# A change to a kernel

A Trainium2 kernel in Tile for eight cores. Each change is traced through the code before it is run; then its result is given, and at the end why.

## The inputs

From the reference program:

~~~python
kernel_name = 'mk_decoder_preln_d1_seqx_r4_d85932'
~~~

The reference program's inputs, by name, type and shape, before any split over the cores:

~~~text
x: bfloat16 [4, 512, 256]
ctx_1024: bfloat16 [4, 64, 256]
L0_attn_query_proj: bfloat16 [16, 16, 256]
L0_attn_key_proj: bfloat16 [16, 16, 256]
L0_attn_value_proj: bfloat16 [16, 64, 256]
L0_attn_output_proj: bfloat16 [256, 16, 64]
L0_xattn_fm_w: bfloat16 [16, 16]
L0_xattn_fm_b: bfloat16 [16]
L0_xattn_fc_w: bfloat16 [256, 512]
L0_xattn_fc_b: bfloat16 [256]
L0_ffn_W_r: bfloat16 [256, 256]
L0_ffn_W_k: bfloat16 [256, 256]
L0_ffn_W_v: bfloat16 [256, 256]
L0_ffn_mu_r: bfloat16 [256]
L0_ffn_mu_k: bfloat16 [256]
~~~

## The kernel

This version passes the check below.

~~~python
import ml_dtypes
import numpy as np
import concourse.bass as bass
from concourse import mybir
from concourse.libnrt import (
    PhysicalAddress,
    get_dma_mask_from_physical,
    logical_to_physical_core_id,
)
F = mybir.ActivationFunctionType
A = mybir.AluOpType
X = mybir.AxisListType.X
BF = mybir.dt.bfloat16
F32 = mybir.dt.float32
HF = mybir.dt.float16
POOL = mybir.EngineType.Pool
B_WO, B_FC, B_WV, B_RK, NB = 0, 8, 12, 14, 22
def input_shard_spec():
    ab = ("core_a", "core_b")
    every = ("core_a", "core_b", "hbm")
    return {
        "x": (ab, None, None),
        "ctx_1024": (ab, None, None),
        "L0_attn_query_proj": (None, "hbm", None),
        "L0_attn_key_proj": ("hbm", None, None),
        "L0_attn_value_proj": ("hbm", None, None),
        "L0_attn_output_proj": (every, None, None),
        "L0_xattn_fc_w": (every, None),
        "L0_ffn_W_r": (every, None),
        "L0_ffn_W_k": (every, None),
        "L0_ffn_W_v": (every, None),
    }
def _peer(arm, rank):
    lg = arm.logical - arm.logical % 8 + rank
    phys = logical_to_physical_core_id(lg % 128, arm.node_id_4, trn_type="TRN2")
    return PhysicalAddress.from_phys(phys), get_dma_mask_from_physical(arm.pa.phys, phys)
def _consts():
    c = np.zeros((128, 128 + 128 + 8 + 4 + 1), np.float32)
    i = np.arange(128)
    c[i, i] = 1.0
    c[:, 128:256] = i[:, None] // 16 == i[None, :] // 16
    c[:, 256:264] = i[:, None] // 16 == np.arange(8)[None, :]
    c[:, 264:268] = ((i[:, None] // 16) % 4 == np.arange(4)[None, :]) / 16.0
    c[:, 268] = np.where(i < 64, 1.0, -1.0)
    sel = np.zeros((16, 1024), np.float32)
    for h in range(16):
        sel[h, 64 * h : 64 * h + 64] = -1.0
    return c.astype(ml_dtypes.bfloat16), sel.astype(ml_dtypes.bfloat16), np.eye(128, dtype=np.float16)
def kernel(tc, ins, outs):
    nc = tc.nc
    out = outs[0]
    cst_np, sel_np, idh_np = _consts()
    cst_d = nc.inline_tensor(cst_np, name="cst_tab")
    sel_d = nc.inline_tensor(sel_np, name="sel_tab")
    idh_d = nc.inline_tensor(idh_np, name="idh_tab")
    ALL = [list(range(8))]
    with (
        tc.sbuf_pool(name="w", bufs=1) as wp,
        tc.sbuf_pool(name="wk", bufs=2) as kp,
        tc.psum_pool(name="px", bufs=1) as px,
        tc.manual_schedule(),
    ):
        def T(shape, dt, name):
            return wp.tile(shape, dt, name=name)
        xn = T([128, 4, 256], BF, "xn")
        cst = T([128, 269], BF, "cst")
        idh_t = T([128, 128], HF, "idh")
        sel = T([16, 1024], BF, "sel")
        wqk = T([128, 2, 256], BF, "wqk")
        wv = T([128, 4, 256], BF, "wv")
        wn = T([32, NB * 128], HF, "wn")
        wrk = T([32, 2, 256], HF, "wrk")
        mub = T([32, 2, 256], HF, "mub")
        fmw = T([16, 16], BF, "fmw")
        fmb_c = T([16, 1], BF, "fmb_c")
        fmb_r = T([1, 16], BF, "fmb_r")
        fcb = T([1, 256], BF, "fcb")
        ctx2 = T([128, 256], BF, "ctx2")
        xw = T([128, 2, 256], BF, "xw")
        g = T([128, 8, 2, 256], BF, "g")
        win = [T([128, 2, 256], HF, f"win{i}") for i in range(4)]
        all_w = T([128, 8, NB * 32], HF, "all_w")
        mine = T([128, NB * 32], HF, "mine")
        hrecv = T([128, 2], HF, "hrecv")
        hsend = T([128, 2], HF, "hsend")
        eps = T([128, 1], F32, "eps")
        ones = T([1, 128], BF, "ones")
        dum = T([128, 1], F32, "dum")
        zer = T([128, 512], BF, "zer")
        xr = ins["x"][0].rearrange("(t p) d -> p t d", p=128)
        nc.sync.dma_start(out=xn[:, 0:2, :], in_=xr[:, 0:2, :])
        nc.scalar.dma_start(out=xn[:, 2:4, :], in_=xr[:, 2:4, :])
        nc.sync.dma_start(out=cst[:], in_=cst_d[:, :])
        nc.scalar.dma_start(out=wqk[:, 1, :], in_=ins["L0_attn_key_proj"].rearrange("h k d -> (h k) d"))
        nc.sync.dma_start(out=wqk[:, 0, :], in_=ins["L0_attn_query_proj"].rearrange("k h d -> h k d"))
        nc.sync.dma_start(out=idh_t[:], in_=idh_d[:, :])
        nc.sync.dma_start(
            out=wv[:],
            in_=ins["L0_attn_value_proj"].rearrange("h v d -> (h v) d").rearrange("(t p) d -> p t d", p=128),
        )
        nc.gpsimd.dma_start(out=wn[:, 0:1024], in_=ins["L0_attn_output_proj"].rearrange("d h v -> d (h v)"))
        nc.gpsimd.dma_start(out=wn[:, 1024:1536], in_=ins["L0_xattn_fc_w"][:, :])
        nc.gpsimd.dma_start(out=wrk[:, 0, :], in_=ins["L0_ffn_W_r"][:, :])
        nc.gpsimd.dma_start(out=wrk[:, 1, :], in_=ins["L0_ffn_W_k"][:, :])
        nc.gpsimd.dma_start(
            out=mub[:, 0, :], in_=ins["L0_ffn_mu_r"].rearrange("(o p) -> o p", o=1).broadcast_to([32, 256])
        )
        nc.gpsimd.dma_start(
            out=mub[:, 1, :], in_=ins["L0_ffn_mu_k"].rearrange("(o p) -> o p", o=1).broadcast_to([32, 256])
        )
        nc.gpsimd.dma_start(out=wn[:, 1536:1792], in_=ins["L0_ffn_W_v"][:, :])
        nc.sync.dma_start(out=ctx2[0:64, :], in_=ins["ctx_1024"][0])
        nc.sync.dma_start(out=ctx2[64:128, :], in_=ins["ctx_1024"][0])
        nc.sync.dma_start(out=fmw[:], in_=ins["L0_xattn_fm_w"][:, :])
        nc.sync.dma_start(out=fmb_c[:], in_=ins["L0_xattn_fm_b"].rearrange("(p o) -> p o", o=1))
        nc.sync.dma_start(out=fmb_r[:], in_=ins["L0_xattn_fm_b"].rearrange("(o p) -> o p", o=1))
        nc.sync.dma_start(out=fcb[:], in_=ins["L0_xattn_fc_b"].rearrange("(o p) -> o p", o=1))
        nc.sync.dma_start(out=sel[:], in_=sel_d[:, :])
        pid = nc.sync.partition_id()
        half = pid & 1
        nc.sync.dma_start(out=xw[:], in_=ins["x"][0, bass.ds(half * 256, 256), :].rearrange("(t p) d -> p t d", p=128))
        ident = cst[:, 0:128]
        idh = idh_t[:]
        bmask = cst[:, 128:256]
        mk4 = cst[:, 264:268]
        nc.vector.memset(zer[:].bitcast(F32), 0.0)
        nc.vector.memset(eps[:], 1e-5)
        neg1 = T([128, 4], F32, "neg1")
        nc.vector.memset(neg1[:], -1.0)
        nc.scalar.activation(dum[:], eps[:], F.Abs_reciprocal_sqrt)
        nc.vector.memset(hrecv[:], 0.0)
        nc.vector.memset(ones[:], 1.0)
        vs = T([128, 8, 4, 2, 64], HF, "vs")
        for hi in range(2):
            nc.vector.memset(vs[:, hi::2, :, 1 - hi, :].bitcast(F32), 0.0)
        VB = T([128, 8, 2, 33], BF, "VB")
        cc_cm = tc.collective(
            replica_groups=ALL,
            shared_outs=[g[:], hrecv[:], all_w[:]] + [w_[:] for w_ in win],
            sems=8,
        )
        cc = cc_cm.__enter__()
        ps_cm = tc.psum_pool(name="ps", bufs=1)
        pp = ps_cm.__enter__()
        def S(shape=(128, 2, 512), dt=F32, name="s"):
            return pp.tile(list(shape), dt, name=name, tag="s", bufs=3)
        def O(shape=(128, 512), dt=F32, name="o"):
            return px.tile(list(shape), dt, name=name, tag="o", bufs=1)
        def PX(shape=(128, 512), dt=F32, name="o"):
            return px.tile(list(shape), dt, name=name, tag="x", bufs=1)
        def warm(n, dst, cols=512):
            for _ in range(n):
                nc.tensor.matmul(dst, zer[:, 0:128], zer[:, 0:cols])
        wt = PX(name="wt")
        warm(7, wt[:])
        mv = T([128, 4, 2], F32, "mv")
        rs = T([128, 4], F32, "rs")
        xh = T([128, 4, 256], HF, "xh")
        bn = T([128, 4, 6], F32, "bn")
        wqkT = T([128, 2, 2, 128], HF, "wqkT")
        wvT = T([128, 2, 512], HF, "wvT")
        xT = T([128, 2, 512], HF, "xT")
        def stats(t):
            nc.vector.bn_stats(bn[:, t, :], xn[:, t, :])
        def aggr(t):
            nc.vector.bn_aggr(mv[:, t, :], bn[:, t, :])
            nc.scalar.activation(rs[:, t : t + 1], mv[:, t, 1:2], F.Abs_reciprocal_sqrt, bias=eps[:])
        tpx = [S((128, 2, 256), HF, f"tpx{i}") for i in range(2)]
        def apply(t):
            nc.vector.tensor_scalar(
                xh[:, t, :], xn[:, t, :], mv[:, t, 0:1], rs[:, t : t + 1], op0=A.subtract, op1=A.mult
            )
        def tr_h(t):
            for b in range(2):
                nc.tensor.transpose(
                    tpx[t // 2][:, b, 128 * (t % 2) : 128 * (t % 2) + 128], xh[:, t, 128 * b : 128 * b + 128], idh
                )
        tpw = O((128, 2, 2, 128), BF, "tpw")
        for i in (1, 0):
            for b in range(2):
                nc.tensor.transpose(tpw[:, i, b, :], wqk[:, i, 128 * b : 128 * b + 128], ident)
        stats(0)
        stats(1)
        aggr(0)
        stats(2)
        aggr(1)
        stats(3)
        apply(0)
        tr_h(0)
        warm(1, wt[:])
        aggr(2)
        apply(1)
        tr_h(1)
        aggr(3)
        nc.scalar.copy(wqkT[:], tpw[:])
        nc.scalar.activation(dum[:], rs[:, 3:4], F.Exp, scale=-1.0)
        apply(2)
        tr_h(2)
        apply(3)
        def hmask(h, n=512):
            return cst[:, 256 + h : 257 + h].broadcast_to([128, n])
        qT = T([128, 512], HF, "qT")
        kT = T([128, 512], HF, "kT")
        kM = [T([128, 512], HF, f"kM{i}") for i in range(8)]
        pq_ = PX(name="pq_")
        pk_ = [O((128, 256), F32, "pk0"), S((128, 256), F32, "pk1")]
        tpv = S((128, 2, 512), BF, "tpv")
        def proj(i, dst, hf):
            for b in range(2):
                nc.tensor.matmul(
                    dst, wqkT[:, i, b, :], xT[:, b, 256 * hf : 256 * hf + 256], start=b == 0, stop=b == 1
                )
        tr_h(3)
        warm(1, wt[:])
        nc.vector.tensor_copy(xT[:, :, 0:256], tpx[0][:])
        nc.vector.tensor_copy(xT[:, :, 256:512], tpx[1][:])
        proj(1, pk_[0][:], 0)
        proj(0, pq_[:, 0:256], 0)
        proj(0, pq_[:, 256:512], 1)
        proj(1, pk_[1][:], 1)
        for b in range(2):
            for r in range(4):
                nc.tensor.transpose(tpv[:, b, 128 * r : 128 * r + 128], wv[:, r, 128 * b : 128 * b + 128], ident)
        nc.vector.tensor_tensor(kM[0][:, 0:256], pk_[0][:], hmask(0, 256), op=A.mult)
        nc.vector.tensor_scalar(qT[:], pq_[:], 0.25, None, op0=A.mult)
        nc.vector.tensor_tensor(kM[0][:, 256:512], pk_[1][:], hmask(0, 256), op=A.mult)
        nc.vector.tensor_copy(wvT[:, 0, :], tpv[:, 0, :])
        for i in range(2):
            nc.scalar.copy(kT[:, 256 * i : 256 * i + 256], pk_[i][:])
        nc.scalar.copy(wvT[:, 1, :], tpv[:, 1, :])
        def emit_kM(h, parts=1):
            n = 512 // parts
            for i in range(parts):
                nc.gpsimd.tensor_tensor(kM[h][:, n * i : n * i + n], kT[:, n * i : n * i + n], hmask(h, n), op=A.mult)
        vN = T([128, 4, 8, 64], HF, "vN")
        def emit_v(t):
            vv = (PX if t % 2 else O)(name="vv")
            if t == 1:
                warm(2, vv[:])
            for b in range(2):
                nc.tensor.matmul(
                    vv[:], xT[:, b, 128 * t : 128 * t + 128], wvT[:, b, :], start=b == 0, stop=b == 1
                )
            dst = vN[:, t].rearrange("p h v -> p (h v)")
            (nc.vector.tensor_copy if t < 2 else nc.scalar.copy)(dst, vv[:])
        def wsl(blk):
            return all_w[:, :, 32 * blk : 32 * blk + 32]
        WK = T([128, 2, 2, 256], HF, "WK")
        def emit_w_fold():
            wab = wn[:, B_RK * 128 :].rearrange("p (a i c) -> p a i c", a=2, i=2)
            nc.gpsimd.tensor_tensor(wab[:, 0], wrk[:], mub[:], op=A.mult)
            nc.gpsimd.tensor_tensor(wab[:, 1], wrk[:], wab[:, 0], op=A.subtract)
            wvb = wn[:, B_WV * 128 : B_RK * 128]
            nc.gpsimd.tensor_scalar(wvb, wvb, 0.5, None, op0=A.mult)
        tws = {}
        def emit_w_pack0():
            tws["w"] = PX((128, NB, 32), HF, "tw")
            for j in range(NB):
                nc.tensor.transpose(tws["w"][:, j, :], wn[:, 128 * j : 128 * j + 128], idh[0:32, 0:32])
        def emit_w_pack1():
            nc.scalar.copy(mine[:], tws["w"][:].rearrange("p a b -> p (a b)"))
            cc.remote_dma_broadcast_einops(all_w[:], mine[:], remote_sem=cc.sems[7], repeat="R p f -> S p R f")
        def emit_w_land():
            cc.wait_inc(cc.sems[7], 16, acquire=[all_w[:]])
            for ab in range(2):
                for c in range(2):
                    nc.gpsimd.tensor_copy(
                        WK[:, ab, c, :].rearrange("p (r j) -> p r j", r=8), wsl(B_RK + 4 * ab + 2 + c)
                    )
        B2 = T([128, 2, 2, 64], HF, "B2")
        bcol = T([128, 1], F32, "bcol")
        sgn = T([128, 1], F32, "sgn")
        KB = T([128, 4, 4, 64], BF, "KB")
        ctxT = T([128, 2, 128], HF, "ctxT")
        KT = T([128, 4, 64], BF, "KT")
        R16 = T([16, 8, 16], BF, "R16")
        FM = T([16, 8, 16], BF, "FM")
        br = T([1, 16, 16], BF, "br")
        def emit_ctx0():
            nc.gpsimd.tensor_copy(sgn[:], cst[:, 268:269])
            nc.gpsimd.memset(VB[:], 0.0)
            nc.gpsimd.memset(VB[0:64, :, 0, 32:33], 1.0)
            nc.gpsimd.memset(VB[64:128, :, 1, 32:33], 1.0)
            nc.gpsimd.tensor_copy(R16[:], ident[0:16, 0:16].unsqueeze(1).broadcast_to([16, 8, 16]))
            nc.gpsimd.tensor_copy(FM[:], fmw[:].unsqueeze(1).broadcast_to([16, 8, 16]))
            nc.gpsimd.tensor_copy(br[:], fmb_r[:].unsqueeze(1).broadcast_to([1, 16, 16]))
        def emit_ctx_t0():
            tws["c"] = PX((128, 2, 128), BF, "tw")
            for b in range(2):
                nc.tensor.transpose(tws["c"][:, b, :], ctx2[:, 128 * b : 128 * b + 128], ident)
        def emit_ctx_t1():
            nc.vector.tensor_copy(ctxT[:], tws["c"][:])
        def emit_ctx_b0():
            pc = tws["b"] = PX((128, 256), F32, "pc")
            r16 = R16[:].rearrange("p a b -> p (a b)")
            nc.tensor.matmul(pc[:, 0:128], FM[:].rearrange("p a b -> p (a b)"), r16)
            nc.tensor.matmul(pc[:, 128:129], r16, fmb_c[:])
        def emit_ctx_b1():
            pc = tws["b"]
            for s in range(2):
                nc.vector.scalar_tensor_tensor(
                    B2[:, :, s, :], pc[:, 0:128].rearrange("p (g e) -> p g e", g=2), 1.0 - 2 * s,
                    bmask.rearrange("p (g e) -> p g e", g=2), op0=A.mult, op1=A.mult,
                )
            nc.vector.tensor_tensor(bcol[:], pc[:, 128:129], sgn[:], op=A.mult)
        zs = T([128, 512], F32, "zs")
        def emit_ctx_z0():
            zc = tws["z"] = PX((128, 512), F32, "zc")
            for gq in range(4):
                nc.tensor.matmul(
                    zc[:, 256 + 64 * gq : 320 + 64 * gq], B2[:, gq % 2].rearrange("p s e -> p (s e)"),
                    ctxT[:, gq // 2, 0:64],
                )
            for b in range(2):
                zb = zc[:, 128 * b : 128 * b + 128]
                nc.tensor.matmul(zb, ones[:], br[:].rearrange("p a b -> p (a b)")[:, 0:128], start=True, stop=False)
                nc.tensor.matmul(
                    zb.rearrange("p (g e) -> p g e", g=2), ctxT[:, b, :], B2[:, :, 0, :], start=False, stop=True
                )
        def emit_ctx_z1():
            nc.vector.tensor_copy(zs[:], tws["z"][:])
        def emit_ctx_z2():
            zc = zs[:]
            nc.scalar.activation(KT[:].rearrange("p g k -> p (g k)"), zc[:, 256:512], F.Exp, bias=bcol[:])
            zv = zc[:, 0:256].rearrange("p (i h e) -> p i h e", i=8, h=2)
            for h in range(2):
                rows = slice(64 * h, 64 * h + 64)
                nc.scalar.activation(VB[rows, :, h, 0:16], zv[rows, :, h, :], F.Exp)
                nc.scalar.activation(VB[rows, :, h, 16:32], zv[rows, :, h, :], F.Exp, scale=-1.0)
        def emit_kb(gq):
            nc.gpsimd.tensor_tensor(
                KB[:, gq],
                KT[:, gq, :].unsqueeze(1).broadcast_to([128, 4, 64]),
                mk4.unsqueeze(2).broadcast_to([128, 4, 64]),
                op=A.mult,
            )
        sums = T([128, 8, 4], F32, "sums")
        rec = T([128, 8, 4], F32, "rec")
        nmx = T([128, 8, 4], F32, "nmx")
        E = [kp.tile([128, 4, 512], HF, name=f"E{i}", tag=f"E{i}", bufs=1) for i in range(3)]
        sc = {}
        def emit_S(gi):
            h, m2 = gi // 2, gi % 2
            sc[gi] = S(name="sc")
            for j in range(2):
                m = 2 * m2 + j
                nc.tensor.matmul(sc[gi][:, j, :], kM[h][:, 128 * m : 128 * m + 128], qT[:])
        def emit_max(gi):
            h, m2 = gi // 2, gi % 2
            nc.vector.tensor_reduce(nmx[:, h, 2 * m2 : 2 * m2 + 2], sc[gi][:], op=A.max, axis=X, negate=True)
        def emit_exp(gi):
            h, m2 = gi // 2, gi % 2
            for j in range(2):
                m = 2 * m2 + j
                nc.scalar.activation(
                    E[h % 3][:, m, :], sc[gi][:, j, :], F.Exp, bias=nmx[:, h, m : m + 1],
                    accum_out=sums[:, h, m : m + 1],
                )
        def emit_vs(h, eng, ms=slice(0, 4)):
            n = ms.stop - ms.start
            if h in (4, 5):
                nc.gpsimd.tensor_tensor(rec[:, h, ms], sums[:, h, ms], neg1[:], op=A.pow)
            else:
                nc.vector.reciprocal(rec[:, h, ms], sums[:, h, ms])
            eng.tensor_tensor(
                vs[:, h, ms, h % 2, :], vN[:, ms, h, :], rec[:, h, ms].unsqueeze(2).broadcast_to([128, n, 64]),
                op=A.mult,
            )
        po = [None]
        def emit_AV(h, ms=(0, 1, 2, 3), halves=(0, 1)):
            hi = h % 2
            if h < 6:
                if hi == 0:
                    po[0] = O(name="po")
                parts = [(po[0][:], slice(0, 512))]
            else:
                parts = []
                for i in halves:
                    if hi == 0 and ms[0] == 0:
                        po[0] = po[0] if i else {}
                        po[0][i] = S((128, 256), F32, "po")
                    parts.append((po[0][i][:], slice(256 * i, 256 * i + 256)))
            for m in ms:
                for p, sl in parts:
                    nc.tensor.matmul(
                        p, vs[:, h, m].rearrange("p a v -> p (a v)"), E[h % 3][:, m, sl],
                        start=hi == 0 and m == 0, stop=hi == 1 and m == 3,
                    )
        def emit_send(i):
            oT = kp.tile([128, 512], HF, name="oT")
            if i == 1:
                nc.scalar.copy(oT[:], po[0][:])
            elif i < 3:
                nc.vector.tensor_copy(oT[:], po[0][:])
            else:
                nc.vector.tensor_copy(oT[:, 0:256], po[0][0][:])
                nc.scalar.copy(oT[:, 256:512], po[0][1][:])
            for arm in tc.SwitchCoreId([POOL]):
                me = arm.logical % 8
                q = me % 2
                pa, mask = _peer(arm, me ^ 1)
                assert mask == 0xFFFF
                cc.remote_dma_fused(
                    [
                        bass.RemoteDMATransfer(
                            dma_engine_mask=mk,
                            src=oT[:, 256 * hf : 256 * hf + 256],
                            dst=bass.Dst(win[i][:, q, :], rid=to.rid, pnc=to.pnc, write_sem=cc.sems[i].sem),
                        )
                        for mk, hf, to in ((0x00FF, 1 - q, pa), (0xFF00, q, arm.pa))
                    ]
                )
        def emit_recv(i):
            cc.wait_inc(cc.sems[i], 16, acquire=[win[i][:]])
        emit_kM(1, 2)
        emit_kM(2)
        emit_w_fold()
        emit_kM(3)
        emit_S(0)
        emit_max(0)
        emit_S(1)
        emit_max(1)
        x1 = {}
        def emit_x1(t, pieces):
            if t not in x1:
                x1[t] = (PX if t == 1 else O)((128, 256), F32, f"x1{t}")
                nc.tensor.matmul(x1[t][:], ident, xw[:, t, :], start=True, stop=False, skip_group_check=True)
            for i in pieces:
                for q in range(2):
                    nc.tensor.matmul(
                        x1[t][:].rearrange("p (r j) -> p r j", r=8),
                        win[i][:, q, 128 * t : 128 * t + 128], wsl(B_WO + 4 * q + i),
                        start=False, stop=(i == 3 and q == 1), skip_group_check=True,
                    )
        for gi in range(16):
            h = gi // 2
            if gi + 2 < 16:
                emit_S(gi + 2)
            if gi == 13:
                emit_vs(6, nc.vector, slice(0, 2))
            elif gi == 14:
                emit_send(2)
                emit_vs(6, nc.vector, slice(2, 4))
            elif gi == 15:
                emit_vs(7, nc.vector, slice(0, 2))
            elif gi % 2 == 0 and h > 0:
                emit_vs(h - 1, nc.gpsimd)
                if 4 <= h + 3 < 8:
                    emit_kM(h + 3)
            if gi % 4 == 2 and 2 < gi < 14 and gi != 10:
                emit_send((gi - 6) // 4)
            emit_exp(gi)
            if gi == 10:
                emit_send(1)
            if gi == 0:
                emit_v(0)
                emit_v(1)
            if gi + 2 < 16:
                emit_max(gi + 2)
            if gi % 2 == 1 and 0 < h < 7:
                emit_AV(h - 1)
            if gi == 0:
                emit_v(2)
            elif gi == 1:
                emit_v(3)
            elif gi == 2:
                emit_w_pack0()
            elif gi == 3:
                emit_w_pack1()
                emit_ctx0()
            elif gi == 5:
                emit_ctx_t0()
            elif gi == 6:
                emit_ctx_t1()
            elif gi == 8:
                emit_ctx_b0()
            elif gi == 9:
                emit_ctx_b1()
            elif gi == 10:
                emit_ctx_z0()
            elif gi == 11:
                emit_ctx_z1()
            elif gi == 12:
                emit_w_land()
                emit_recv(0)
            elif gi == 13:
                emit_recv(1)
            elif gi == 14:
                emit_AV(6, (0, 1), (0,))
                emit_x1(1, (0, 1))
            elif gi == 15:
                emit_AV(6, (0, 1), (1,))
                emit_AV(6, (2, 3))
                emit_AV(7, (0, 1))
                emit_x1(0, (0, 1))
                emit_recv(2)
        emit_ctx_z2()
        emit_kb(0)
        emit_kb(1)
        emit_vs(7, nc.vector, slice(2, 4))
        emit_AV(7, (2, 3))
        emit_send(3)
        emit_kb(2)
        emit_kb(3)
        ps_cm.__exit__(None, None, None)
        pq_cm = tc.psum_pool(name="pq", bufs=1)
        pq = pq_cm.__enter__()
        def BG(shape, dt, name):
            return pq.tile(list(shape), dt, name=name, tag="b", bufs=4)
        def O2(shape, dt, name):
            return pq.tile(list(shape), dt, name=name, tag="o2", bufs=2)
        for t in (1, 0):
            emit_x1(t, (2,))
        nc.scalar.activation(dum[:], sums[:, 7, 3:4], F.Abs_reciprocal_sqrt)
        emit_recv(3)
        emit_x1(1, (3,))
        emit_x1(0, (3,))
        TT = (1, 0)
        mv_ = {t: T([128, 2], F32, f"mvp{t}") for t in TT}
        rs_ = {t: T([128, 1], F32, f"rsp{t}") for t in TT}
        bn_ = {t: T([128, 6], F32, f"bnp{t}") for t in TT}
        xq = {t: T([128, 256], HF, f"xq{t}") for t in TT}
        def ln_stats(t):
            nc.vector.bn_stats(bn_[t][:], x1[t][:])
            nc.vector.bn_aggr(mv_[t][:], bn_[t][:])
            nc.scalar.activation(rs_[t][:], mv_[t][:, 1:2], F.Abs_reciprocal_sqrt, bias=eps[:])
        def ln_apply(t):
            nc.vector.tensor_scalar(xq[t][:], x1[t][:], mv_[t][:, 0:1], rs_[t][:], op0=A.subtract, op1=A.mult)
        def tr_x(t):
            tq = O2((128, 2, 128), HF, "tq")
            for b in range(2):
                nc.tensor.transpose(tq[:, b, :], xq[t][:, 128 * b : 128 * b + 128], idh)
            return tq
        def fill(n):
            w_ = O2((128, 512), F32, "wt2")
            warm(n, w_[:])
        qTt, oTt = {}, {}
        UN = [(t, b) for t in TT for b in range(2)]
        wt2 = BG((128, 512), F32, "wt2")
        warm(5, wt2[:])
        for t in TT:
            ln_stats(t)
        for t in TT:
            ln_apply(t)
        nc.scalar.activation(dum[:], rs_[0][:], F.Exp, scale=-1.0)
        for t in TT:
            tq = tr_x(t)
            qTt[t] = kp.tile([128, 2, 128], HF, name="qTt")
            nc.vector.tensor_copy(qTt[t][:], tq[:])
        Q = {t: kp.tile([128, 4, 128], BF, name="Q") for t in TT}
        mx = {t: kp.tile([128, 16], BF, name="mx") for t in TT}
        mxT = {u_: kp.tile([8, 128], BF, name="mxT", bufs=4) for u_ in UN}
        ET = {t: kp.tile([128, 8, 128], BF, name="ET") for t in TT}
        ob = {t: kp.tile([128, 2, 8, 32], BF, name="ob") for t in TT}
        sn, st, u = {}, {}, {}
        def emit_Q(t, b):
            zq = O2((128, 2, 128), F32, "zq")
            for g2 in range(2):
                nc.tensor.matmul(zq[:, g2, :], B2[:, g2].rearrange("p s e -> p (s e)"), qTt[t][:, b, :])
            nc.scalar.activation(Q[t][:, 2 * b : 2 * b + 2, :], zq[:], F.Exp, bias=bcol[:])
        def emit_sn(t, b):
            sn[t, b] = BG((128, 2, 256), F32, "sn")
            for g2 in range(2):
                gq = 2 * b + g2
                nc.tensor.matmul(sn[t, b][:, g2, :], Q[t][:, gq, :], KB[:, gq].rearrange("p h k -> p (h k)"))
            nc.vector.tensor_reduce(
                mx[t][:, 8 * b : 8 * b + 8], sn[t, b][:].rearrange("p g (h k) -> p (g h) k", k=64), op=A.max, axis=X
            )
        def emit_tm(t, b, eng):
            tm = O2((8, 128), BF, "tm")
            nc.tensor.transpose(tm[:], mx[t][:, 8 * b : 8 * b + 8], ident)
            eng(mxT[t, b][:], tm[:])
        def emit_st_kb(t, b):
            st[t, b] = BG((128, 4, 128), F32, "st")
            for j in range(4):
                i = 4 * b + j
                c = 128 * (i % 2)
                nc.tensor.matmul(
                    st[t, b][:, j, :], KB[:, i // 2].rearrange("p h k -> p (h k)")[:, c : c + 128],
                    Q[t][:, i // 2, :], start=j == 0, stop=False, skip_group_check=True,
                )
        def emit_st_sel(t, b):
            for j in range(4):
                nc.tensor.matmul(
                    st[t, b][:, j, :], sel[0:8, 128 * j : 128 * j + 128], mxT[t, b][:], start=False, stop=True,
                    skip_group_check=True,
                )
            nc.scalar.activation(ET[t][:, 4 * b : 4 * b + 4, :], st[t, b][:], F.Exp)
        def emit_u(t, b):
            u[t, b] = BG((128, 4, 66), F32, "u")
            for j in range(4):
                i = 4 * b + j
                nc.tensor.matmul(
                    u[t, b][:, j, :], ET[t][:, i, :], VB[:, i].rearrange("p h f -> p (h f)"),
                    start=True, stop=True, skip_group_check=True,
                )
        def emit_ob(t, b):
            ru = kp.tile([128, 8], F32, name="ru")
            uv = u[t, b][:].rearrange("p j (h f) -> p (j h) f", f=33)
            nc.vector.reciprocal(ru[:], uv[:, :, 32])
            nc.vector.tensor_tensor(
                ob[t][:, b], uv[:, :, 0:32], ru[:].unsqueeze(2).broadcast_to([128, 8, 32]), op=A.mult
            )
        def emit_to(t, b, eng):
            obf = ob[t][:].rearrange("p b h f -> p (b h f)")
            if b == 0:
                oTt[t] = kp.tile([128, 4, 128], BF, name="oTt")
            to = O2((128, 2, 128), BF, "to")
            for c in range(2):
                nc.tensor.transpose(to[:, c, :], obf[:, 256 * b + 128 * c : 256 * b + 128 * c + 128], ident)
            eng(oTt[t][:, 2 * b : 2 * b + 2, :], to[:])
        def emit_fc(t, b):
            for c in (2 * b, 2 * b + 1):
                nc.tensor.matmul(
                    x1[t][:].rearrange("p (r j) -> p r j", r=8), oTt[t][:, c, :], wsl(B_FC + c),
                    start=False, stop=c == 3, skip_group_check=True,
                )
        emit_Q(1, 0)
        emit_Q(1, 1)
        emit_sn(1, 0)
        emit_Q(0, 0)
        emit_sn(1, 1)
        emit_Q(0, 1)
        emit_sn(0, 0)
        emit_sn(0, 1)
        for t in TT:
            nc.tensor.matmul(x1[t][:], ones[:], fcb[:], start=False, stop=False, skip_group_check=True)
        act, dve = nc.scalar.copy, nc.vector.tensor_copy
        emit_tm(1, 0, act)
        emit_st_kb(1, 0)
        emit_st_sel(1, 0)
        emit_tm(1, 1, dve)
        emit_st_kb(1, 1)
        emit_st_sel(1, 1)
        emit_tm(0, 0, dve)
        emit_st_kb(0, 0)
        emit_st_sel(0, 0)
        emit_tm(0, 1, dve)
        emit_u(1, 0)
        emit_st_kb(0, 1)
        emit_st_sel(0, 1)
        nc.scalar.activation(dum[:], ET[0][:, 7, 0:1], F.Abs_reciprocal_sqrt, bias=eps[:])
        emit_ob(1, 0)
        emit_u(1, 1)
        emit_to(1, 0, dve)
        emit_ob(1, 1)
        emit_u(0, 0)
        emit_fc(1, 0)
        emit_ob(0, 0)
        emit_to(1, 1, dve)
        emit_u(0, 1)
        emit_to(0, 0, dve)
        emit_ob(0, 1)
        emit_fc(1, 1)
        emit_to(0, 1, dve)
        ln_stats(1)
        emit_fc(0, 0)
        emit_fc(0, 1)
        xp = T([128, 2, 257], HF, "xp")
        y = T([128, 2, 256], BF, "y")
        kr_, ff, th_ = {}, {}, {}
        def emit_xp(t):
            tq = tr_x(t)
            if t == 1:
                nc.vector.tensor_copy(hsend[:], tq[:, :, 127])
            nc.vector.tensor_copy(xp[:, :, 1 + 128 * t : 129 + 128 * t], tq[:])
            if t == 1:
                for arm in tc.SwitchCoreId([POOL]):
                    me = arm.logical % 8
                    if me % 2 == 0:
                        pa, mask = _peer(arm, me ^ 1)
                        cc.remote_dma(
                            hrecv[:], hsend[:], remote_sem=cc.sems[4], pid=pa.pnc, routing_id=pa.rid,
                            dma_engine_mask=mask,
                        )
                    else:
                        cc.wait_inc(cc.sems[4], 16, acquire=[hrecv[:]])
        def emit_shift(t, ab):
            if ab == 0:
                ff[t] = [BG((128, 256), F32, "ff") for _ in range(2)]
            sl = slice(1 - ab + 128 * t, 129 - ab + 128 * t)
            for c in range(2):
                for d in range(2):
                    nc.tensor.matmul(
                        ff[t][0][:, 128 * d : 128 * d + 128], WK[:, ab, c, 128 * d : 128 * d + 128],
                        xp[:, c, sl], start=ab + c + d == 0, stop=ab == 1 and c == 1, skip_group_check=True,
                    )
            for c in range(2):
                nc.tensor.matmul(
                    ff[t][1][:].rearrange("p (r j) -> p r j", r=8), xp[:, c, sl],
                    wsl(B_RK + 4 * ab + c), start=ab + c == 0, stop=ab + c == 2,
                )
        def emit_ka(t):
            kr_[t] = kp.tile([128, 256], F32, name="kr")
            nc.scalar.activation(kr_[t][:], ff[t][0][:], F.Relu)
            ka = kp.tile([128, 2, 128], BF, name="ka")
            nc.scalar.activation(ka[:].rearrange("p d n -> p (d n)"), kr_[t][:], F.Square)
            kr_[t] = ka
        def emit_th(t):
            th_[t] = kp.tile([128, 256], F32, name="th")
            nc.scalar.activation(th_[t][:], ff[t][1][:], F.Tanh, scale=0.5)
        def emit_out(t):
            kv = O2((128, 256), F32, "kv")
            for d in range(2):
                nc.tensor.matmul(
                    kv[:].rearrange("p (r j) -> p r j", r=8), kr_[t][:, d, :], wsl(B_WV + d),
                    start=d == 0, stop=d == 1,
                )
            tmp = kp.tile([128, 256], F32, name="tmp")
            nc.vector.scalar_tensor_tensor(tmp[:], th_[t][:], 1.0, kv[:], op0=A.add, op1=A.mult)
            nc.vector.tensor_tensor(y[:, t, :], tmp[:], x1[t][:], op=A.add)
            for arm in tc.SwitchCoreId([POOL]):
                me = arm.logical % 8
                pa, mask = _peer(arm, 0)
                cc.remote_dma(
                    g[:, me, t, :], y[:, t, :], remote_sem=cc.sems[5 + t], pid=pa.pnc, routing_id=pa.rid,
                    dma_engine_mask=mask,
                )
        ln_apply(1)
        ln_stats(0)
        emit_xp(1)
        nc.scalar.activation(dum[:], rs_[0][:], F.Tanh)
        ln_apply(0)
        emit_shift(1, 0)
        emit_xp(0)
        emit_shift(1, 1)
        emit_ka(1)
        emit_th(1)
        emit_shift(0, 0)
        nc.vector.tensor_copy(xp[:, :, 0], hrecv[:])
        emit_out(1)
        emit_shift(0, 1)
        emit_ka(0)
        emit_th(0)
        emit_out(0)
        for t in TT:
            for arm in tc.SwitchCoreId([POOL, mybir.EngineType.SP]):
                me = arm.logical % 8
                if me == 0:
                    tot = 0
                    for r in range(8):
                        src, _ = _peer(arm, r)
                        tot += bin(get_dma_mask_from_physical(src.phys, arm.pa.phys)).count("1")
                    cc.wait_inc(cc.sems[5 + t], tot, acquire=[g[:, :, t, :]])
                    nc.sync.dma_start(
                        out=out.rearrange("b (h t p) d -> p (b h) t d", h=2, p=128)[:, :, t, :], in_=g[:, :, t, :]
                    )
        pq_cm.__exit__(None, None, None)
        cc_cm.__exit__(None, None, None)
~~~

## The check

Each version is built for the chip and then run in the instruction-level simulator with its race detector on. The run must end, and the outputs must be finite and agree with the reference within bounds. A version can fail by a data race, a semaphore race, a deadlock, NaN or inf, wrong values, a read of memory that it has not written, or a refusal by the build. The simulator fills memory that was never written with NaN and refuses most reads of bytes that still belong to an earlier tile. Tile gives a tile its slot at its first write; tiles of one tag take their slots in the order in which the code first writes them, while other ready work may be reordered; a deadlock over slots is found when the kernel is built. The race detector takes semaphore waits and drains, with what follows from them, as order. Queue order serves between TensorE's matmuls and transposes, except in the row-tile case below; on another engine it does not order a compute instruction's write after an earlier compute instruction's read, whatever the distance. It also counts as data races, when nothing orders them, two engines on one PSUM bank and 32-partition quadrant, reads included; two matmuls from different row tiles of one tiling mode into one bank and quadrant; and two Pool instructions in which different Q7 cores both read or both write the same 16 partitions, the cores being counted from each operand's start partition. A wait on an engine's compute instruction covers its earlier compute instructions. Most reads of SBUF or PSUM bytes last written under another tensor's name are refused, padding included.

## Change 1, to the kernel above

~~~diff
--- before.py
+++ after.py
@@ -202,8 +202,8 @@
         qT = T([128, 512], HF, "qT")
         kT = T([128, 512], HF, "kT")
         kM = [T([128, 512], HF, f"kM{i}") for i in range(8)]
-        pq_ = PX(name="pq_")
         pk_ = [O((128, 256), F32, "pk0"), S((128, 256), F32, "pk1")]
+        pq_ = [PX((128, 256), F32, "pq0"), S((128, 256), F32, "pq1")]
         tpv = S((128, 2, 512), BF, "tpv")
         def proj(i, dst, hf):
             for b in range(2):
@@ -215,14 +215,15 @@
         nc.vector.tensor_copy(xT[:, :, 0:256], tpx[0][:])
         nc.vector.tensor_copy(xT[:, :, 256:512], tpx[1][:])
         proj(1, pk_[0][:], 0)
-        proj(0, pq_[:, 0:256], 0)
-        proj(0, pq_[:, 256:512], 1)
+        proj(0, pq_[0][:], 0)
+        proj(0, pq_[1][:], 1)
         proj(1, pk_[1][:], 1)
         for b in range(2):
             for r in range(4):
                 nc.tensor.transpose(tpv[:, b, 128 * r : 128 * r + 128], wv[:, r, 128 * b : 128 * b + 128], ident)
         nc.vector.tensor_tensor(kM[0][:, 0:256], pk_[0][:], hmask(0, 256), op=A.mult)
-        nc.vector.tensor_scalar(qT[:], pq_[:], 0.25, None, op0=A.mult)
+        nc.vector.tensor_scalar(qT[:, 0:256], pq_[0][:], 0.25, None, op0=A.mult)
+        nc.scalar.activation(qT[:, 256:512], pq_[1][:], F.Copy, scale=0.25)
         nc.vector.tensor_tensor(kM[0][:, 256:512], pk_[1][:], hmask(0, 256), op=A.mult)
         nc.vector.tensor_copy(wvT[:, 0, :], tpv[:, 0, :])
         for i in range(2):
@@ -254,11 +255,13 @@
             nc.gpsimd.tensor_scalar(wvb, wvb, 0.5, None, op0=A.mult)
         tws = {}
         def emit_w_pack0():
+            wo = O(name="wo")
+            warm(2, wo[:])
             tws["w"] = PX((128, NB, 32), HF, "tw")
             for j in range(NB):
                 nc.tensor.transpose(tws["w"][:, j, :], wn[:, 128 * j : 128 * j + 128], idh[0:32, 0:32])
         def emit_w_pack1():
-            nc.scalar.copy(mine[:], tws["w"][:].rearrange("p a b -> p (a b)"))
+            nc.vector.tensor_copy(mine[:], tws["w"][:].rearrange("p a b -> p (a b)"))
             cc.remote_dma_broadcast_einops(all_w[:], mine[:], remote_sem=cc.sems[7], repeat="R p f -> S p R f")
         def emit_w_land():
             cc.wait_inc(cc.sems[7], 16, acquire=[all_w[:]])
@@ -318,7 +321,7 @@
                     zb.rearrange("p (g e) -> p g e", g=2), ctxT[:, b, :], B2[:, :, 0, :], start=False, stop=True
                 )
         def emit_ctx_z1():
-            nc.vector.tensor_copy(zs[:], tws["z"][:])
+            nc.scalar.copy(zs[:], tws["z"][:])
         def emit_ctx_z2():
             zc = zs[:]
             nc.scalar.activation(KT[:].rearrange("p g k -> p (g k)"), zc[:, 256:512], F.Exp, bias=bcol[:])
@@ -436,32 +439,32 @@
             h = gi // 2
             if gi + 2 < 16:
                 emit_S(gi + 2)
+            if gi % 2 == 0 and gi > 3:
+                emit_AV(h - 2, (2, 3))
             if gi == 13:
                 emit_vs(6, nc.vector, slice(0, 2))
             elif gi == 14:
+                emit_vs(6, nc.vector, slice(2, 4))
                 emit_send(2)
-                emit_vs(6, nc.vector, slice(2, 4))
             elif gi == 15:
                 emit_vs(7, nc.vector, slice(0, 2))
             elif gi % 2 == 0 and h > 0:
                 emit_vs(h - 1, nc.gpsimd)
                 if 4 <= h + 3 < 8:
                     emit_kM(h + 3)
-            if gi % 4 == 2 and 2 < gi < 14 and gi != 10:
-                emit_send((gi - 6) // 4)
+            if gi == 1:
+                emit_v(1)
             emit_exp(gi)
-            if gi == 10:
-                emit_send(1)
             if gi == 0:
                 emit_v(0)
-                emit_v(1)
             if gi + 2 < 16:
                 emit_max(gi + 2)
+            if gi in (6, 10):
+                emit_send((gi - 6) // 4)
             if gi % 2 == 1 and 0 < h < 7:
-                emit_AV(h - 1)
-            if gi == 0:
+                emit_AV(h - 1, (0, 1))
+            if gi == 1:
                 emit_v(2)
-            elif gi == 1:
                 emit_v(3)
             elif gi == 2:
                 emit_w_pack0()
@@ -491,8 +494,8 @@
             elif gi == 15:
                 emit_AV(6, (0, 1), (1,))
                 emit_AV(6, (2, 3))
+                emit_x1(0, (0, 1))
                 emit_AV(7, (0, 1))
-                emit_x1(0, (0, 1))
                 emit_recv(2)
         emit_ctx_z2()
         emit_kb(0)
@@ -586,6 +589,8 @@
                     skip_group_check=True,
                 )
             nc.scalar.activation(ET[t][:, 4 * b : 4 * b + 4, :], st[t, b][:], F.Exp)
+        def fz(n, i=0):
+            warm(n, ff[TT[i]][i][:], 256)
         def emit_u(t, b):
             u[t, b] = BG((128, 4, 66), F32, "u")
             for j in range(4):
@@ -615,6 +620,7 @@
                     x1[t][:].rearrange("p (r j) -> p r j", r=8), oTt[t][:, c, :], wsl(B_FC + c),
                     start=False, stop=c == 3, skip_group_check=True,
                 )
+        ff = {}
         emit_Q(1, 0)
         emit_Q(1, 1)
         emit_sn(1, 0)
@@ -622,43 +628,46 @@
         emit_sn(1, 1)
         emit_Q(0, 1)
         emit_sn(0, 0)
-        emit_sn(0, 1)
-        for t in TT:
-            nc.tensor.matmul(x1[t][:], ones[:], fcb[:], start=False, stop=False, skip_group_check=True)
         act, dve = nc.scalar.copy, nc.vector.tensor_copy
         emit_tm(1, 0, act)
         emit_st_kb(1, 0)
+        emit_tm(1, 1, act)
+        emit_sn(0, 1)
         emit_st_sel(1, 0)
-        emit_tm(1, 1, dve)
+        emit_tm(0, 0, dve)
         emit_st_kb(1, 1)
         emit_st_sel(1, 1)
-        emit_tm(0, 0, dve)
+        emit_tm(0, 1, dve)
         emit_st_kb(0, 0)
         emit_st_sel(0, 0)
-        emit_tm(0, 1, dve)
-        emit_u(1, 0)
         emit_st_kb(0, 1)
         emit_st_sel(0, 1)
         nc.scalar.activation(dum[:], ET[0][:, 7, 0:1], F.Abs_reciprocal_sqrt, bias=eps[:])
+        emit_u(1, 0)
         emit_ob(1, 0)
         emit_u(1, 1)
         emit_to(1, 0, dve)
         emit_ob(1, 1)
+        for t in TT:
+            nc.tensor.matmul(x1[t][:], ones[:], fcb[:], start=False, stop=False, skip_group_check=True)
         emit_u(0, 0)
         emit_fc(1, 0)
         emit_ob(0, 0)
         emit_to(1, 1, dve)
         emit_u(0, 1)
+        ff[1] = [BG((128, 256), F32, "ff") for _ in range(2)]
+        fz(1)
+        emit_ob(0, 1)
         emit_to(0, 0, dve)
-        emit_ob(0, 1)
         emit_fc(1, 1)
-        emit_to(0, 1, dve)
+        emit_to(0, 1, act)
         ln_stats(1)
         emit_fc(0, 0)
         emit_fc(0, 1)
+        fz(4)
         xp = T([128, 2, 257], HF, "xp")
         y = T([128, 2, 256], BF, "y")
-        kr_, ff, th_ = {}, {}, {}
+        kr_, th_ = {}, {}
         def emit_xp(t):
             tq = tr_x(t)
             if t == 1:
@@ -676,8 +685,6 @@
                     else:
                         cc.wait_inc(cc.sems[4], 16, acquire=[hrecv[:]])
         def emit_shift(t, ab):
-            if ab == 0:
-                ff[t] = [BG((128, 256), F32, "ff") for _ in range(2)]
             sl = slice(1 - ab + 128 * t, 129 - ab + 128 * t)
             for c in range(2):
                 for d in range(2):
@@ -719,10 +726,13 @@
         ln_apply(1)
         ln_stats(0)
         emit_xp(1)
+        ff[0] = [BG((128, 256), F32, "ff") for _ in range(2)]
         nc.scalar.activation(dum[:], rs_[0][:], F.Tanh)
         ln_apply(0)
+        fz(2, 1)
         emit_shift(1, 0)
         emit_xp(0)
+        fz(2, 1)
         emit_shift(1, 1)
         emit_ka(1)
         emit_th(1)
~~~

### Trace

1. The hunks in order:
 - `pq_` becomes two 256-column tiles, tags "x" and "s". The second half of `qT` is written by ScalarE.
 - `emit_w_pack0` gains `wo` (tag "o") and two warm matmuls. The `mine` copy moves to VectorE.
 - The `zs` copy moves to ScalarE.
 - Main loop: `emit_AV` splits into `(0, 1)` on odd trips and `(2, 3)` on even trips. The sends, `emit_v` and `emit_vs(6, ...)` move.
 - gi 15: `emit_x1(0, ...)` goes before `emit_AV(7, ...)`.
 - Tail: `fz` is added, `ff` is made earlier, and `emit_tm`, `emit_sn`, the `fcb` matmuls, `emit_ob` and `emit_to` are reordered (tags "b", "o2").

2. Slots of "s" (3 slots of 2 banks). First writes run tpx0, tpx1, pq1, pk1, tpv, sc0, sc1. Does a wait close a cycle? pq1 takes the third slot. pk1 waits for tpx0, freed by the first `xT` copy. tpv waits for tpx1, freed by the second. sc0 waits for pq1, freed by the new ScalarE activation, which needs only `proj(0, pq_[1][:], 1)`. sc1 waits for pk1, freed by its `kM[0]` and `kT` reads. Every release is issued ahead of its waiter, so there is no cycle.

3. `nc.scalar.activation(qT[:, 256:512], pq_[1][:], F.Copy, scale=0.25)` reads fp32 PSUM and writes SBUF, legal for ScalarE, and computes 0.25·x. The two halves cover all 512 columns before `emit_S(0)`. Closed.

4. `emit_v` moves. PE order is S(2), v0, S(3), warm, v1, v2, v3. v1 takes "x" after pq0, freed by VectorE. v2 takes "o" after v0's VectorE copy, and v3 takes "x" after v1's. VectorE runs vv0, max 2, vv1, max 3. S(3) needs exp(0), which needs max(0). No cycle.

5. `wo` takes "o" after vv2, which ScalarE copies at gi 1. Nothing reads it, and TensorE finishes with it before `po`. `tw` is 22·32·2 = 1408 bytes, one bank. `mine` is written whole by VectorE before the broadcast. Closed.

6. `zs` on ScalarE: `zc` is fp32, `zs` is fp32 SBUF, and the readers in `emit_ctx_z2` follow. x1[1] takes "x" at gi 14, after that copy frees `zc`. Closed.

7. The split of `emit_AV`, by hand:
 - gi 3 (h=1): `emit_AV(0, (0, 1))`.
 - gi 4 (h=2): `emit_AV(0, (2, 3))`.
 - gi 5: head 1, m 0 and 1. gi 6: head 1, m 2 and 3, then send 0.
 - gi 7 and 8: head 2. gi 9 and 10: head 3, then send 1.
 - gi 11 and 12: head 4. gi 13 and 14: head 5, then send 2.
 Each (h, m) occurs once, so coverage is complete. E buffers: exp at gi 6 writes E[0] for head 3, while head 0's last read is at gi 4. That closes too.

8. Which tile does each half write? The body is unedited: `if h < 6:` / `if hi == 0:` / `po[0] = O(name="po")`. That test does not look at `ms`. In the h ≥ 6 branch the test is `hi == 0 and ms[0] == 0`. So at gi 3, head 0 makes tile P1 and writes m=0 with start=True and m=1 with start=False. At gi 4, head 0 again has hi = 0, so `O(name="po")` makes a second tile P2. Its m=2 and m=3 matmuls have `start=hi == 0 and m == 0`, which is False. Head 1 at gi 5 and 6 has hi = 1 and goes on in P2. `emit_send(0)` reads P2.

9. Does the single slot save it? Tag "o" has bufs=1, so P2 lies on P1's bank. P1 has no later access, so its release follows m=1 and no deadlock arises. No other "o" tile comes between gi 3 and gi 4. The Trainium skill's PSUM page says a matmul without `first_mm` adds where the written bit is set. The m=0 start set the bits on all 512 columns, so on silicon P2 would add onto P1's partial sum and the numbers would come out right.

10. Under the check, that first m=2 matmul reads the bank in order to add. The bytes were last written under P1, and P2 has written nothing. The check refuses most reads of bytes last written under another tensor's name. An accumulating matmul over set bits is such a read. It recurs for head 2 at gi 8 and head 4 at gi 12. What stays open is whether the accumulate is counted as a read; if it is not, the arithmetic is right.

11. Sends: send 0 follows `emit_AV(1, (2, 3))` within gi 6, and gi 7 makes the next `po` afterwards. Send 2 follows `emit_AV(5, (2, 3))` and precedes the `po[0] = {}` of head 6. x1[0] takes "o" after send 2's copy. Closed.

12. Tag "b" (4 slots), first writes: wt2, sn10, sn11, sn00, st10, sn01, st11, st00, st01, u10, u11, u00, u01, ff[1][0], ff[0][1], ff[1][1], ff[0][0]. st10 waits for wt2. sn01 waits for the reduce of sn10. By st01's first write the reduce of sn01 is done, since `emit_tm(0, 1)` reads its result, so a slot is free. u11, u00 and u01 wait for the exps of st11, st00 and st01. The four `ff` tiles wait for the four `emit_ob` reads, all issued in time: `fz(1)` needs only `emit_ob(1, 0)`. No cycle.

13. `fz` index: TT = (1, 0), so i=0 gives ff[1][0] and i=1 gives ff[0][1]. ff[0] is made before `fz(2, 1)`. The zeros are discarded because `emit_shift` begins each tile with start, which clears the bank's bits. The last `fz` comes before `emit_shift(0, 0)`. Closed.

14. "o2" and the tm order: tm00 waits for tm10's ScalarE copy and tm01 for tm11's; both stand ahead of the ET exps on ScalarE. `emit_sn(0, 1)` precedes `emit_tm(0, 1)`. The `fcb` matmuls still precede `emit_fc(1, 0)`. Nothing found.

15. Weighing: the fault is step 8, on every schedule. At gi 4 the second half of head 0 accumulates in a fresh tile whose bytes still belong to the tile of the first half. The forecast is a refused read of another tile's data. A pass through the shared address is the remaining possibility.

Verdict before the run: it reads memory that it has not written, or goes out of bounds (chance of passing: 17 in 100).

### Result

The version read memory that it had not written, or went out of bounds.

~~~text
concourse.bass_interp.WorkerFailure: Worker process crashed during simulation: 1 (exit code 1), 2 (exit code 1), 3 (exit code 1), 4 (exit code 1), 5 (exit code 1), 6 (exit code 1), 7 (exit code 1), 8 (exit code 1)
Worker 1 raised RuntimeError: Attempt to read data for psum tensor po_384 (id: 24) accessed memory that's potentially conflicting with
- po_369 (line 148, id: 22)
(The other workers' errors are in this exception's `raised`, and on stderr.)
~~~

## Trying a fix

Step 8 found it: in the message `po_384` (id 24) is likely its P2, made at gi 4, and `po_369` (id 22, line 148) its P1. The repair must create the tile once per head pair; the h ≥ 6 branch already tests `ms[0] == 0`.

~~~diff
--- before.py
+++ after.py
@@ -374,5 +374,5 @@
             hi = h % 2
             if h < 6:
-                if hi == 0:
+                if hi == 0 and ms[0] == 0:
                     po[0] = O(name="po")
                 parts = [(po[0][:], slice(0, 512))]
~~~

Heads 0, 2 and 4 now make one tile each at gi 3, 7 and 11, and all eight matmuls of a head pair go into it before the send at gi 6, 10 or 14. No other "o" tile is written in between, and the slot count stays one. The added risk is small; what remains is that the early stop hid a race in the reordered tail, where recounting finds none. Chance of passing: 88 in 100.

The patched version passed the check.

The pass confirms that one tile per head pair removes the refusal, and that no fault behind it stops the check; the patched version was not run on a chip. The patch removes the misuse that the check refused: the second half now accumulates in the tile that its start opened. With one slot the matmuls go to the same bank in the same order with or without it, so what it changes is the tile name under which the check sees the accumulation, not the sums. It adds no wait and gives up no part of the change. The printed code shows no other place to mend, since the h ≥ 6 branch already tests `ms`.

## Why change 1 failed

The rule that decides the case is that an accumulating matmul counts as a read under its own tile's name. It follows from the message together with the code: the message reports a read, and the second tile's first access is such a matmul.

Before the change each of heads 0 to 5, the only ones that the `h < 6` branch serves, had one call with all four m, so the call that made the tile also held its start.

On a chip (not run) the one slot puts both tiles on the same bank. No other "o" tile comes between, and by the Trainium skill's PSUM page the bits set by m = 0 remain set, so m = 2 would add onto the intended partial sum. The printed code points to an objection by the checker only.

The trace in hindsight. The forecast was right. Step 8 decided it, by noting that the `h < 6` test does not look at `ms`; step 10 carried it to the refusal. The result settles step 10's doubt "whether the accumulate is counted as a read": it is. The pass of the patched version bears out that no second fault stood behind this one. One number was worth a recount: u00 and u01 read the last exps, so every tile of tag "b" ahead of u10 is freed before `fz(1)`; once u10 is freed too, at most u11, u00 and u01 hold slots and one of the 4 is free for ff[1][0], so "`fz(1)` needs only `emit_ob(1, 0)`" holds. Step 7's gi list and step 2's slot order also recount correctly.

To carry over. When a helper that allocates a PSUM tile is split into several calls per accumulation group, check that only the call holding the `start=True` matmul allocates; a later call that allocates anew accumulates into a tile it never wrote.
